# Column filtering moved out of the matmuls: per-tile column sums and differences on GpSimd, high parts on ScalarE, and a rebalanced unit schedule

A Trainium2 kernel in raw Bass, reviewed for correctness before it was run.

## The reference

~~~python
import numpy as np
import jax
import jax.numpy as jnp
def _softmax(x, axis=-1):
    return jax.nn.softmax(x, axis=axis)
def _gelu(x):
    return jax.nn.gelu(x, approximate=True)
def _silu(x):
    return jax.nn.silu(x)
def _sigmoid(x):
    return jax.nn.sigmoid(x)
def _layernorm(x, axis=-1, eps=1e-5):
    m = jnp.mean(x, axis=axis, keepdims=True)
    v = jnp.var(x, axis=axis, keepdims=True)
    return (x - m) / jnp.sqrt(v + eps)
def _scatter_add(tgt, idx, src, axis=0):
    return tgt.at[idx].add(src)
def _segment_sum(src, seg, n):
    return jax.ops.segment_sum(src, seg, n)
kernel_name = 'mk_conv_seq_d2_conv_nchw16_4f304d'
def setup_inputs(seed: int = 0):
    np.random.seed(seed)
    _w = jnp.asarray
    def _rec_inputs():
        import jax
        import jax.numpy as jnp
        _gk = jax.random.key(seed)
        x = 0.0002103 + 1 * jax.random.normal(jax.random.fold_in(_gk, 1), (8, 16, 512, 512), jnp.float32)
        return x
    x = _rec_inputs()
    def _L0_conv_setup():
        import jax, jax.numpy as jnp
        import numpy as np
        SOBEL_X = jnp.array([[-1.0, 0.0, 1.0], [-2.0, 0.0, 2.0], [-1.0, 0.0, 1.0]], dtype=jnp.float32) / 8.0
        SOBEL_Y = jnp.array([[-1.0, -2.0, -1.0], [0.0, 0.0, 0.0], [1.0, 2.0, 1.0]], dtype=jnp.float32) / 8.0
        TIME_STEPS = 10
        DT = 0.01
        EPS = 1e-06
        def _dwconv(u, k2d):
            C = u.shape[1]
            k = jnp.broadcast_to(k2d[None, None], (C, 1, 3, 3))
            return jax.lax.conv_general_dilated(u, k, window_strides=(1, 1), padding=((1, 1), (1, 1)), dimension_numbers=('NCHW', 'OIHW', 'NCHW'), feature_group_count=C)
        def _derivs(u):
            ux = _dwconv(u, SOBEL_X)
            uy = _dwconv(u, SOBEL_Y)
            uxx = _dwconv(ux, SOBEL_X)
            uxy = _dwconv(ux, SOBEL_Y)
            uyy = _dwconv(uy, SOBEL_Y)
            c = lambda t: jnp.clip(t, -10.0, 10.0)
            return (c(ux), c(uy), c(uxx), c(uxy), c(uyy))
        key = jax.random.key(seed)
        x = jax.random.normal(key, (8, 16, 512, 512), dtype=jnp.float32)
        return {'x': x, 'alpha_param': jnp.float32(0.1), 'beta_param': jnp.float32(0.01)}
    _L0_conv_all = _L0_conv_setup()
    _L0_conv_in = {k: v for k, v in _L0_conv_all.items() if k in ('alpha_param', 'beta_param', )}
    del _L0_conv_all
    def _L1_conv_setup():
        import jax, jax.numpy as jnp
        import numpy as np
        SOBEL_X = jnp.array([[-1.0, 0.0, 1.0], [-2.0, 0.0, 2.0], [-1.0, 0.0, 1.0]], dtype=jnp.float32) / 8.0
        SOBEL_Y = jnp.array([[-1.0, -2.0, -1.0], [0.0, 0.0, 0.0], [1.0, 2.0, 1.0]], dtype=jnp.float32) / 8.0
        TIME_STEPS = 10
        DT = 0.01
        EPS = 1e-06
        def _dwconv(u, k2d):
            C = u.shape[1]
            k = jnp.broadcast_to(k2d[None, None], (C, 1, 3, 3))
            return jax.lax.conv_general_dilated(u, k, window_strides=(1, 1), padding=((1, 1), (1, 1)), dimension_numbers=('NCHW', 'OIHW', 'NCHW'), feature_group_count=C)
        def _derivs(u):
            ux = _dwconv(u, SOBEL_X)
            uy = _dwconv(u, SOBEL_Y)
            uxx = _dwconv(ux, SOBEL_X)
            uxy = _dwconv(ux, SOBEL_Y)
            uyy = _dwconv(uy, SOBEL_Y)
            c = lambda t: jnp.clip(t, -10.0, 10.0)
            return (c(ux), c(uy), c(uxx), c(uxy), c(uyy))
        key = jax.random.key(seed)
        x = jax.random.normal(key, (8, 16, 512, 512), dtype=jnp.float32)
        return {'x': x, 'alpha_param': jnp.float32(0.1), 'beta_param': jnp.float32(0.01)}
    _L1_conv_all = _L1_conv_setup()
    _L1_conv_in = {k: v for k, v in _L1_conv_all.items() if k in ('alpha_param', 'beta_param', )}
    del _L1_conv_all
    return {
        "x": x,
        "L0_conv_alpha_param": _L0_conv_in["alpha_param"],
        "L0_conv_beta_param": _L0_conv_in["beta_param"],
        "L1_conv_alpha_param": _L1_conv_in["alpha_param"],
        "L1_conv_beta_param": _L1_conv_in["beta_param"],
    }
def reference(x, L0_conv_alpha_param, L0_conv_beta_param, L1_conv_alpha_param, L1_conv_beta_param):
    import jax
    import jax.numpy as jnp
    def _L0_conv_ref(x, alpha_param, beta_param):
        import jax, jax.numpy as jnp
        import numpy as np
        SOBEL_X = jnp.array([[-1.0, 0.0, 1.0], [-2.0, 0.0, 2.0], [-1.0, 0.0, 1.0]], dtype=jnp.float32) / 8.0
        SOBEL_Y = jnp.array([[-1.0, -2.0, -1.0], [0.0, 0.0, 0.0], [1.0, 2.0, 1.0]], dtype=jnp.float32) / 8.0
        TIME_STEPS = 10
        DT = 0.01
        EPS = 1e-06
        def _dwconv(u, k2d):
            C = u.shape[1]
            k = jnp.broadcast_to(k2d[None, None], (C, 1, 3, 3))
            return jax.lax.conv_general_dilated(u, k, window_strides=(1, 1), padding=((1, 1), (1, 1)), dimension_numbers=('NCHW', 'OIHW', 'NCHW'), feature_group_count=C)
        def _derivs(u):
            ux = _dwconv(u, SOBEL_X)
            uy = _dwconv(u, SOBEL_Y)
            uxx = _dwconv(ux, SOBEL_X)
            uxy = _dwconv(ux, SOBEL_Y)
            uyy = _dwconv(uy, SOBEL_Y)
            c = lambda t: jnp.clip(t, -10.0, 10.0)
            return (c(ux), c(uy), c(uxx), c(uxy), c(uyy))
        alpha = jnp.abs(alpha_param)
        beta = jnp.abs(beta_param)
        def step(u, _):
            ux, uy, uxx, uxy, uyy = _derivs(u)
            g2 = ux * ux + uy * uy
            denK = jnp.maximum(1.0 + g2, EPS)
            K = jnp.clip((uxx * uyy - uxy * uxy) / (denK * denK + EPS), -5.0, 5.0)
            denH = jnp.sqrt(1.0 + g2 + EPS)
            H = ((1.0 + uy * uy) * uxx - 2.0 * ux * uy * uxy + (1.0 + ux * ux) * uyy) / (2.0 * denH ** 3 + EPS)
            H = jnp.clip(H, -5.0, 5.0)
            diff = jnp.clip(alpha * K + beta * H, -1.0, 1.0)
            u = u + DT * diff
            u = jnp.pad(u[:, :, 1:-1, 1:-1], ((0, 0), (0, 0), (1, 1), (1, 1)), mode='edge')
            return (u, None)
        u, _ = jax.lax.scan(step, x, None, length=TIME_STEPS)
        return 0.7 * u + 0.3 * x
    def _L1_conv_ref(x, alpha_param, beta_param):
        import jax, jax.numpy as jnp
        import numpy as np
        SOBEL_X = jnp.array([[-1.0, 0.0, 1.0], [-2.0, 0.0, 2.0], [-1.0, 0.0, 1.0]], dtype=jnp.float32) / 8.0
        SOBEL_Y = jnp.array([[-1.0, -2.0, -1.0], [0.0, 0.0, 0.0], [1.0, 2.0, 1.0]], dtype=jnp.float32) / 8.0
        TIME_STEPS = 10
        DT = 0.01
        EPS = 1e-06
        def _dwconv(u, k2d):
            C = u.shape[1]
            k = jnp.broadcast_to(k2d[None, None], (C, 1, 3, 3))
            return jax.lax.conv_general_dilated(u, k, window_strides=(1, 1), padding=((1, 1), (1, 1)), dimension_numbers=('NCHW', 'OIHW', 'NCHW'), feature_group_count=C)
        def _derivs(u):
            ux = _dwconv(u, SOBEL_X)
            uy = _dwconv(u, SOBEL_Y)
            uxx = _dwconv(ux, SOBEL_X)
            uxy = _dwconv(ux, SOBEL_Y)
            uyy = _dwconv(uy, SOBEL_Y)
            c = lambda t: jnp.clip(t, -10.0, 10.0)
            return (c(ux), c(uy), c(uxx), c(uxy), c(uyy))
        alpha = jnp.abs(alpha_param)
        beta = jnp.abs(beta_param)
        def step(u, _):
            ux, uy, uxx, uxy, uyy = _derivs(u)
            g2 = ux * ux + uy * uy
            denK = jnp.maximum(1.0 + g2, EPS)
            K = jnp.clip((uxx * uyy - uxy * uxy) / (denK * denK + EPS), -5.0, 5.0)
            denH = jnp.sqrt(1.0 + g2 + EPS)
            H = ((1.0 + uy * uy) * uxx - 2.0 * ux * uy * uxy + (1.0 + ux * ux) * uyy) / (2.0 * denH ** 3 + EPS)
            H = jnp.clip(H, -5.0, 5.0)
            diff = jnp.clip(alpha * K + beta * H, -1.0, 1.0)
            u = u + DT * diff
            u = jnp.pad(u[:, :, 1:-1, 1:-1], ((0, 0), (0, 0), (1, 1), (1, 1)), mode='edge')
            return (u, None)
        u, _ = jax.lax.scan(step, x, None, length=TIME_STEPS)
        return 0.7 * u + 0.3 * x
    def _gn(v, G=8, eps=1e-5):
        B_, C_, H_, W_ = v.shape
        g = v.reshape(B_, G, C_ // G, H_, W_)
        m = jnp.mean(g, axis=(2, 3, 4), keepdims=True)
        s = jnp.var(g, axis=(2, 3, 4), keepdims=True)
        return ((g - m) / jnp.sqrt(s + eps)).reshape(v.shape)
    def _ln_c(v, eps=1e-6):
        m = jnp.mean(v, axis=1, keepdims=True)
        s = jnp.var(v, axis=1, keepdims=True)
        return (v - m) / jnp.sqrt(s + eps)
    def _ln_t(v, eps=1e-5):
        m = jnp.mean(v, axis=-1, keepdims=True)
        s = jnp.var(v, axis=-1, keepdims=True)
        return (v - m) / jnp.sqrt(s + eps)
    def _to_tokens(v):
        B_, C_, H_, W_ = v.shape
        return v.reshape(B_, C_, H_ * W_).transpose(0, 2, 1)
    def _from_tokens(t, like):
        B_, C_, H_, W_ = like.shape
        return t.transpose(0, 2, 1).reshape(B_, C_, H_, W_)
    x = _L0_conv_ref(x, L0_conv_alpha_param, L0_conv_beta_param)
    x = _L1_conv_ref(x, L1_conv_alpha_param, L1_conv_beta_param)
    return x
_drawn_inputs = setup_inputs
def setup_inputs(seed=0):
    import zlib
    import numpy as np
    out = dict(_drawn_inputs(seed))
    spreads = {}
    factors = {}
    for name, (base, spread) in spreads.items():
        noise = np.random.default_rng([zlib.crc32(name.encode()), seed]).standard_normal(out[name].shape)
        drawn = base * np.exp(spread * noise) if base else spread * noise
        out[name] = jnp.asarray(drawn.astype(out[name].dtype))
    for name, factor in factors.items():
        out[name] = (out[name] * factor).astype(out[name].dtype)
    return out
~~~

## The kernel before

This version passed the check below.

~~~python
from contextlib import ExitStack
import concourse.bass as bass
from concourse import mybir
ALU = mybir.AluOpType
ACT = mybir.ActivationFunctionType
F32 = mybir.dt.float32
F32R = mybir.dt.float32r
I32 = mybir.dt.int32
AX = mybir.AxisListType
P = 128
IMAGES = 8
STRIDE = 124
CLASSES = 4
TAIL_ROWS = P // IMAGES
UNIT = 3
PAD = 2
STEPS = 10
LAYERS = 2
DT = 0.01
EPS = 1e-6
LN2 = 0.6931471805599453
SAFE_MAX = 9.7
SMOOTH = {-1: 1, 0: 2, 1: 1}
SLOPE = {-1: -1, 1: 1}
SMOOTH2 = {-2: 1, -1: 4, 0: 6, 1: 4, 2: 1}
SMOOTH_SLOPE = {-2: -1, -1: -2, 1: 2, 2: 1}
SLOPE2 = {-2: 1, 0: -2, 2: 1}
FIELDS = {
    "b": (SLOPE, SMOOTH, 1 / 8),
    "r": (SLOPE2, SMOOTH2, 1 / 64),
    "a": (SMOOTH, SLOPE, 1 / 8),
    "q": (SMOOTH_SLOPE, SMOOTH_SLOPE, 1 / 64),
    "p": (SMOOTH2, SLOPE2, 1 / 64),
}
BANDS = [(f, w) for f, (_, cols, _) in FIELDS.items() for w in sorted(set(cols.values()))]
def curvature_flow(nc, x, alphas, betas, out):
    n_images, rows, cols = x.shape
    groups = n_images // IMAGES
    slots = CLASSES * IMAGES + 1
    tail = slots - 1
    units = slots // UNIT
    layer_units = units * STEPS
    width = cols + 2 * PAD
    tail_row = STRIDE * CLASSES
    assert slots % UNIT == 0 and units % 2 == 1 and layer_units % 2 == 0
    assert tail_row + TAIL_ROWS == rows and n_images % IMAGES == 0
    saved = nc.dram_tensor("layer_input", (P, slots, cols), F32).ap()
    with ExitStack() as ctx:
        def sb(name, shape, dt=F32):
            return ctx.enter_context(nc.sbuf_tensor(name, shape, dt))
        def sem(name):
            return ctx.enter_context(nc.semaphore(name))
        U = sb("state", [P, slots, width])
        HI = [sb(f"state_hi{i}", [P, UNIT, width], F32R) for i in range(2)]
        LO = [sb(f"state_lo{i}", [P, UNIT, width], F32R) for i in range(2)]
        W = sb("bands", [P, 2, len(BANDS), P], F32R)
        base = sb("bases", [P, 2, len(FIELDS), P])
        kinds = ["bs", "bb", "rs", "aa", "qq", "g", "rk"]
        work = sb("work", [P, 2 * len(kinds) * UNIT, cols])
        buf = {k: [work[:, (2 * i + h) * UNIT:(2 * i + h + 1) * UNIT, :] for h in range(2)]
               for i, k in enumerate(kinds)}
        BS, BB, RS, AA, QQ, G, RK = (buf[k] for k in kinds)
        stage = work[:, 0:slots, :]
        params = sb("params", [P, 4])
        factor = sb("factors", [P, LAYERS, 6])
        cur = sb("factors_of_layer", [P, 6])
        peak = sb("peaks", [P, CLASSES + 1])
        peak_all = sb("peaks_of_all_rows", [P, CLASSES + 1])
        peak1 = sb("peak", [P, 1])
        clip_flag = sb("clip_flag", [P, 1], I32)
        def bank(name):
            return ctx.enter_context(nc.psum_tensor(name, [P, cols], F32))
        PB, PR = [bank("ps_b")] * 2, [bank("ps_r")] * 2
        PA, PQ, PP = ([bank(f"ps_{f}{i}") for i in range(2)] for f in "aqp")
        PS = {"b": PB, "r": PR, "a": PA, "q": PQ, "p": PP}
        zeroed = sem("zeroed")
        based = sem("based")
        banded = sem("banded")
        params_in = sem("params_in")
        setup = sem("setup")
        loading = sem("loading")
        loaded = sem("loaded")
        peaked = sem("peaked")
        peak_reduced = sem("peak_reduced")
        flag_made = sem("flag_made")
        factors_set = sem("factors_set")
        staging = sem("staging")
        staged = sem("staged")
        scaled = sem("scaled")
        blended = sem("blended")
        storing = sem("storing")
        state_saved = sem("state_saved")
        hi_made = sem("hi_made")
        split_made = sem("split_made")
        ready = {f: sem(f"{f}_ready") for f in FIELDS}
        clipped = sem("clipped")
        b_read, r_read = sem("b_read"), sem("r_read")
        a_squared, q_squared = sem("a_squared"), sem("q_squared")
        a_read, q_read, p_read = sem("a_read"), sem("q_read"), sem("p_read")
        g_made = sem("g_made")
        t1_made, t2_made = sem("t1_made"), sem("t2_made")
        k_numer = sem("k_numer")
        d_squared, k_logged, k_recip = sem("d_squared"), sem("k_logged"), sem("k_recip")
        h_logged, h_powered, h_logged2, h_recip = (sem(n) for n in ("h_logged", "h_powered", "h_logged2", "h_recip"))
        h_sum1, h_numer = sem("h_sum1"), sem("h_numer")
        k_scaled, k_clipped = sem("k_scaled"), sem("k_clipped")
        h_scaled, h_clipped = sem("h_scaled"), sem("h_clipped")
        d_summed, d_clipped = sem("d_summed"), sem("d_clipped")
        added, updated = sem("added"), sem("updated")
        moving = sem("moving")
        exchanged = sem("exchanged")
        SPLIT0 = 4
        BANK1, BANK2 = 1, 2
        BUF = 2
        EXCH = units - 3
        block = ctx.enter_context(nc.Block())
        @block.sync
        def _(sp):
            for n, v in enumerate([*alphas, *betas]):
                sp.dma_start(params[:, n:n + 1], v.partition_broadcast(P)).then_inc(params_in, 16)
            sp.sem_inc(exchanged, EXCH)
            sp.sem_inc(state_saved, 1)
            sp.wait_ge(zeroed, 2)
            def exchange(m, s0):
                n = 0
                def move(dst, src):
                    nonlocal n
                    sp.dma_start(dst, src).then_inc(moving, 16)
                    n += 1
                if m < 3:
                    k = min(UNIT, IMAGES - UNIT * m)
                    move(U[0:1, s0:s0 + k, :], U[1:2, s0:s0 + k, :])
                if m == 2:
                    move(U[126:128, 0:1, :], U[2:4, IMAGES:IMAGES + 1, :])
                if m >= 3:
                    k = min(UNIT, tail - UNIT * m)
                    up = s0 - IMAGES
                    move(U[126:128, bass.ds(up, k), :], U[2:4, bass.ds(s0, k), :])
                    down = s0 - 1
                    move(U[0:2, bass.ds(down, UNIT), :], U[124:126, bass.ds(down - IMAGES, UNIT), :])
                if m == units - 1:
                    for i in range(IMAGES):
                        t0, s = TAIL_ROWS * i, tail - IMAGES + i
                        move(U[t0:t0 + 2, tail, :], U[124:126, s, :])
                        move(U[126:128, s, :], U[t0 + 2:t0 + 4, tail, :])
                    move(U[TAIL_ROWS - 1:P:TAIL_ROWS, tail, :], U[TAIL_ROWS - 2:P:TAIL_ROWS, tail, :])
                sp.wait_ge(moving, 16 * n)
                sp.sem_clear(moving)
                sp.sem_inc(exchanged, 1)
            def all_steps(layer_no):
                with sp.Fori(0, STEPS) as step:
                    first = layer_no * layer_units + step * units
                    for m in range(3):
                        sp.wait_ge(updated, first + (m + 1 + BUF))
                        exchange(m, UNIT * m)
                    with sp.Fori(3, units - 1) as m:
                        sp.wait_ge(updated, first + m + (1 + BUF))
                        exchange(3, m * UNIT)
                    sp.wait_ge(updated, first + (units + BUF))
                    exchange(units - 1, UNIT * (units - 1))
            with sp.Fori(0, groups) as g:
                im0 = g * IMAGES
                def image_rows(dst, src, own):
                    pairs = []
                    for c in range(CLASSES):
                        lo, hi = (0 if c == 0 else 2, P - 2) if own else (0, P)
                        pairs.append((dst[lo:hi, c * IMAGES:(c + 1) * IMAGES, :],
                                      src[bass.ds(im0, IMAGES), c * STRIDE + lo:c * STRIDE + hi, :].rearrange("i r c -> r i c")))
                    lo = 2 if own else 0
                    for i in range(IMAGES):
                        pairs.append((dst[TAIL_ROWS * i + lo:TAIL_ROWS * (i + 1), tail, :],
                                      src[im0 + i, tail_row + lo:rows, :]))
                    return pairs
                data = U[:, :, PAD:PAD + cols]
                pairs = image_rows(data, x, False)
                for a, b in pairs:
                    sp.dma_start(a, b).then_inc(loading, 16)
                sp.wait_ge(loading, 16 * len(pairs))
                sp.sem_clear(loading)
                sp.sem_inc(loaded, 1)
                for layer in range(LAYERS):
                    all_steps(g * LAYERS + layer)
                    pairs = image_rows(stage, x, False) if layer == 0 else [(stage, saved)]
                    for a, b in pairs:
                        sp.dma_start(a, b).then_inc(staging, 16)
                    sp.wait_ge(staging, 16 * len(pairs))
                    sp.sem_clear(staging)
                    sp.sem_inc(staged, 1)
                    sp.wait_ge(blended, (g * LAYERS + layer) * (CLASSES + 1) + (CLASSES + 2))
                    pairs = [(saved, data)] if layer == 0 else [(b, a) for a, b in image_rows(data, out, True)]
                    for a, b in pairs:
                        sp.dma_start(a, b).then_inc(storing, 16)
                    sp.wait_ge(storing, 16 * len(pairs))
                    sp.sem_clear(storing)
                    sp.sem_inc(state_saved, 1)
        @block.gpsimd
        def _(pool):
            pool.memset(U[:, :, 0:PAD], 0.0).then_inc(zeroed, 1)
            pool.memset(U[:, :, PAD + cols:width], 0.0).then_inc(zeroed, 1)
            pool.wait_ge(zeroed, 2)
            pool.sem_inc(k_numer, BUF)
            pool.sem_inc(updated, BUF)
            count = 0
            def chain(ins):
                nonlocal count
                ins.then_inc(based, 1)
                count += 1
                pool.wait_ge(based, count)
            for f, (taps, _, scale) in enumerate(FIELDS.values()):
                m = base[:, 0, f, :]
                chain(pool.memset(m, 0.0))
                for d, tap in taps.items():
                    chain(pool.affine_select(out=m, in_=m, compare_op=ALU.not_equal, fill=tap * scale, base=-d,
                                             pattern=[[-1, P]], channel_multiplier=1))
                blocks = base[:, 1, f, :].rearrange("p (b c) -> p b c", b=IMAGES)
                chain(pool.affine_select(out=blocks, in_=m.rearrange("p (b c) -> p b c", b=IMAGES),
                                         compare_op=ALU.is_ge, fill=0.0, base=0,
                                         pattern=[[-TAIL_ROWS, IMAGES], [0, TAIL_ROWS]], channel_multiplier=1))
                chain(pool.affine_select(out=blocks, in_=blocks,
                                         compare_op=ALU.is_ge, fill=0.0, base=TAIL_ROWS - 1,
                                         pattern=[[TAIL_ROWS, IMAGES], [0, TAIL_ROWS]], channel_multiplier=-1))
            def slots_of(k):
                return (k % units) * UNIT
            def split(n, h):
                s = slots_of(n)
                u = U[:, bass.ds(s, UNIT), :]
                pool.wait_ge(exchanged, n + 1)
                pool.wait_ge(ready["p"], n * UNIT + (SPLIT0 - UNIT))
                pool.tensor_copy(HI[h][:], u).then_inc(hi_made, 1)
                pool.wait_ge(hi_made, n + 1)
                pool.tensor_tensor(LO[h][:], u, HI[h][:].bitcast(F32), ALU.subtract).then_inc(split_made, 1)
            def k_numerator(n, h):
                pool.wait_ge(p_read, n * UNIT + (UNIT + BANK2))
                pool.tensor_tensor(RS[h], RS[h], QQ[h], ALU.subtract).then_inc(k_numer, 1)
            def update(n, h):
                s = slots_of(n)
                inner = U[:, bass.ds(s, UNIT), PAD + 1:PAD + cols - 1]
                pool.wait_ge(d_clipped, n + 1)
                pool.tensor_tensor(inner, inner, RK[h][:, :, 1:cols - 1], ALU.add).then_inc(added, 1)
                pool.wait_ge(added, n + 1)
                pool.tensor_copy(U[:, bass.ds(s, UNIT), PAD:PAD + cols:cols - 1],
                                 U[:, bass.ds(s, UNIT), PAD + 1:PAD + cols - 1:cols - 3]).then_inc(updated, 1)
            with pool.Fori(0, groups) as g:
                pool.wait_ge(loaded, g + 1)
                pool.wait_ge(peaked, (g + 1) * (CLASSES + 1))
                pool.partition_all_reduce(peak_all[:], peak[:], P, bass.bass_isa.ReduceOp.max).then_inc(peak_reduced, 1)
                with pool.Fori(0, LAYERS) as layer:
                    n0 = (g * LAYERS + layer) * layer_units
                    pool.wait_ge(blended, (g * LAYERS + layer) * (CLASSES + 1) + 1)
                    split(n0, 0)
                    split(n0 + 1, 1)
                    k_numerator(n0, 0)
                    split(n0 + 2, 0)
                    pool.wait_ge(state_saved, g * LAYERS + layer + 1)
                    with pool.Fori(n0 + 2, n0 + (layer_units - 2), 2) as k:
                        for h in range(2):
                            k_numerator(k + (h - 1), 1 - h)
                            update(k + (h - 2), h)
                            split(k + (h + 1), 1 - h)
                    k = n0 + layer_units
                    k_numerator(k - 3, 1)
                    update(k - 4, 0)
                    split(k - 1, 1)
                    k_numerator(k - 2, 0)
                    update(k - 3, 1)
                    k_numerator(k - 1, 1)
                    update(k - 2, 0)
                    update(k - 1, 1)
        @block.tensor
        def _(pe):
            pe.wait_ge(banded, 2)
            pe.sem_inc(ready["p"], SPLIT0)
            bank_free = {"b": b_read, "r": r_read, "a": a_read, "q": q_read, "p": p_read}
            def unit(n, h, last):
                pe.wait_ge(split_made, n + 1)
                for j in range(UNIT):
                    kind = 1 if last and j == UNIT - 1 else 0
                    t = n * UNIT + j
                    half = (h + j) % 2
                    for f, (_, taps, _) in FIELDS.items():
                        pe.wait_ge(bank_free[f], t + 1)
                        ps = PS[f][half]
                        parts = [(d, w, part[h]) for d, w in taps.items() for part in (HI, LO)]
                        for i, (d, w, part) in enumerate(parts):
                            mm = pe.matmul(ps[:], W[:, kind, BANDS.index((f, w)), :],
                                           part[:, j, PAD + d:PAD + d + cols],
                                           start=(i == 0), stop=(i == len(parts) - 1))
                        mm.then_inc(ready[f], 1)
            with pe.Fori(0, groups * LAYERS * layer_units, 2 * units) as n0:
                with pe.Fori(n0, n0 + (units - 1), 2) as n:
                    unit(n, 0, False)
                    unit(n + 1, 1, False)
                unit(n0 + (units - 1), 0, True)
                with pe.Fori(n0 + units, n0 + (2 * units - 1), 2) as n:
                    unit(n, 1, False)
                    unit(n + 1, 0, False)
                unit(n0 + (2 * units - 1), 1, True)
        @block.scalar
        def _(act):
            act.preload_act_table_set("natural_log_exp_and_others")
            act.sem_inc(b_read, BANK1)
            act.sem_inc(r_read, BANK1)
            def squares(n, h, j, clip):
                t = n * UNIT + j
                half = (h + j) % 2
                if clip:
                    act.wait_ge(clipped, t + 1)
                else:
                    act.wait_ge(ready["b"], t + 1)
                if j == 0:
                    act.wait_ge(h_scaled, n + 1)
                act.activation(BS[h][:, j, :], PS["b"][half][:], ACT.Copy)
                act.activation(BB[h][:, j, :], PS["b"][half][:], ACT.Square).then_inc(b_read, 1)
                if not clip:
                    act.wait_ge(ready["r"], t + 1)
                if j == 0:
                    act.wait_ge(d_summed, n + 1)
                act.activation(RS[h][:, j, :], PS["r"][half][:], ACT.Copy).then_inc(r_read, 1)
                if not clip:
                    act.wait_ge(ready["a"], t + 1)
                act.activation(AA[h][:, j, :], PS["a"][half][:], ACT.Square).then_inc(a_squared, 1)
                if not clip:
                    act.wait_ge(ready["q"], t + 1)
                if j == 0:
                    act.wait_ge(k_numer, n + 1)
                act.activation(QQ[h][:, j, :], PS["q"][half][:], ACT.Square).then_inc(q_squared, 1)
            def k_chain(n, h, i):
                if i == 0:
                    act.wait_ge(g_made, n * UNIT + UNIT)
                    act.wait_ge(updated, n + 1)
                    act.activation(RK[h], G[h], ACT.Square, bias=1.0).then_inc(d_squared, 1)
                if i == 1:
                    act.wait_ge(d_squared, n + 1)
                    act.activation(RK[h], RK[h], ACT.Ln, bias=EPS).then_inc(k_logged, 1)
                if i == 2:
                    act.wait_ge(k_logged, n + 1)
                    act.activation(RK[h], RK[h], ACT.Exp, scale=-1.0).then_inc(k_recip, 1)
            def h_chain(n, h, i):
                if i == 0:
                    act.wait_ge(d_squared, n + 1)
                    act.activation(G[h], G[h], ACT.Ln, bias=1.0 + EPS).then_inc(h_logged, 1)
                if i == 1:
                    act.wait_ge(h_logged, n + 1)
                    act.activation(G[h], G[h], ACT.Exp, scale=1.5, bias=LN2).then_inc(h_powered, 1)
                if i == 2:
                    act.wait_ge(h_powered, n + 1)
                    act.activation(G[h], G[h], ACT.Ln, bias=EPS).then_inc(h_logged2, 1)
                if i == 3:
                    act.wait_ge(h_logged2, n + 1)
                    act.activation(G[h], G[h], ACT.Exp, scale=-1.0).then_inc(h_recip, 1)
            def unit(n, h, clip):
                squares(n, h, 0, clip)
                k_chain(n - 1, 1 - h, 0)
                k_chain(n - 1, 1 - h, 1)
                h_chain(n - 1, 1 - h, 0)
                squares(n, h, 1, clip)
                k_chain(n - 1, 1 - h, 2)
                h_chain(n - 1, 1 - h, 1)
                h_chain(n - 1, 1 - h, 2)
                squares(n, h, 2, clip)
                h_chain(n - 1, 1 - h, 3)
            def layer_steps(n0, clip):
                for j in range(UNIT):
                    squares(n0, 0, j, clip)
                with act.Fori(n0 + 1, n0 + (layer_units - 1), 2) as n:
                    unit(n, 1, clip)
                    unit(n + 1, 0, clip)
                unit(n0 + (layer_units - 1), 1, clip)
                for i in range(3):
                    k_chain(n0 + (layer_units - 1), 1, i)
                for i in range(4):
                    h_chain(n0 + (layer_units - 1), 1, i)
            with act.Fori(0, groups) as g:
                act.wait_ge(flag_made, g + 1)
                clips = act.value_load(clip_flag[0:1, 0:1], min_val=0, max_val=1)
                with act.Fori(0, LAYERS) as layer:
                    n0 = (g * LAYERS + layer) * layer_units
                    with act.If(clips == 0):
                        layer_steps(n0, False)
                    with act.Else():
                        layer_steps(n0, True)
                    act.wait_ge(staged, g * LAYERS + layer + 1)
                    for c in range(CLASSES + 1):
                        part = stage[:, c * IMAGES:min((c + 1) * IMAGES, slots), :]
                        act.activation(part, part, ACT.Copy, scale=0.3).then_inc(scaled, 1)
        @block.vector
        def _(dve):
            for s, v in ((a_read, BANK2), (q_read, BANK2), (p_read, BANK2), (h_scaled, BUF), (d_summed, BUF)):
                dve.sem_inc(s, v)
            dve.wait_ge(based, sum(len(t[0]) + 3 for t in FIELDS.values()))
            for kind in range(2):
                for i, (f, w) in enumerate(BANDS):
                    last = dve.tensor_scalar(W[:, kind, i, :], base[:, kind, list(FIELDS).index(f), :], float(w), None, ALU.mult)
                last.then_inc(banded, 1)
            dve.wait_ge(params_in, 16 * 2 * LAYERS)
            dve.scalar_tensor_tensor(out=peak[:, 0:4], in0=params[:], scalar=-1.0, in1=params[:],
                                     op0=ALU.mult, op1=ALU.max).then_inc(setup, 1)
            dve.wait_ge(setup, 1)
            for layer in range(LAYERS):
                for i in range(2):
                    for j, v in enumerate((DT, 5 * DT, -5 * DT)):
                        last = dve.tensor_scalar(factor[:, layer, 3 * i + j:3 * i + j + 1],
                                                 peak[:, i * LAYERS + layer:i * LAYERS + layer + 1], v, None, ALU.mult)
            last.then_inc(setup, 1)
            dve.wait_ge(setup, 2)
            dve.sem_inc(blended, 1)
            def products(n, h, j, clip):
                t = n * UNIT + j
                half = (h + j) % 2
                if clip:
                    for f in FIELDS:
                        dve.wait_ge(ready[f], t + (1 + SPLIT0 if f == "p" else 1))
                        last = dve.tensor_scalar(PS[f][half][:], PS[f][half][:], 10.0, -10.0, ALU.min, ALU.max)
                    last.then_inc(clipped, 1)
                bs, bb, rs, aa, gg = (x[h][:, j, :] for x in (BS, BB, RS, AA, G))
                dve.wait_ge(a_squared, t + 1)
                dve.tensor_tensor(bs, PS["a"][half][:], bs, ALU.mult).then_inc(a_read, 1)
                dve.tensor_tensor(gg, aa, bb, ALU.add).then_inc(g_made, 1)
                dve.wait_ge(q_squared, t + 1)
                dve.wait_ge(a_read, t + (1 + BANK2))
                dve.scalar_tensor_tensor(out=bs, in0=bs, scalar=-2.0, in1=PS["q"][half][:],
                                         op0=ALU.mult, op1=ALU.mult).then_inc(q_read, 1)
                dve.scalar_tensor_tensor(out=aa, in0=aa, scalar=1.0, in1=rs, op0=ALU.add, op1=ALU.mult).then_inc(t2_made, 1)
                dve.wait_ge(ready["p"], t + (1 + SPLIT0))
                dve.scalar_tensor_tensor(out=bb, in0=bb, scalar=1.0, in1=PS["p"][half][:],
                                         op0=ALU.add, op1=ALU.mult).then_inc(t1_made, 1)
                dve.tensor_tensor(rs, PS["p"][half][:], rs, ALU.mult).then_inc(p_read, 1)
            def finish(n, h, i):
                if i == 0:
                    dve.wait_ge(t2_made, n * UNIT + UNIT)
                    dve.wait_ge(t1_made, n * UNIT + UNIT)
                    dve.tensor_tensor(BB[h], BB[h], AA[h], ALU.add).then_inc(h_sum1, 1)
                if i == 1:
                    dve.wait_ge(k_numer, n + (1 + BUF))
                    dve.wait_ge(k_recip, n + 1)
                    dve.scalar_tensor_tensor(out=RS[h], in0=RS[h], scalar=cur[:, 0:1], in1=RK[h],
                                             op0=ALU.mult, op1=ALU.mult).then_inc(k_scaled, 1)
                    dve.wait_ge(h_sum1, n + 1)
                    dve.tensor_tensor(BB[h], BB[h], BS[h], ALU.add).then_inc(h_numer, 1)
                    dve.wait_ge(k_scaled, n + 1)
                    dve.tensor_scalar(RS[h], RS[h], cur[:, 1:2], cur[:, 2:3], ALU.min, ALU.max).then_inc(k_clipped, 1)
                if i == 2:
                    dve.wait_ge(h_numer, n + 1)
                    dve.wait_ge(h_recip, n + 1)
                    dve.scalar_tensor_tensor(out=RK[h], in0=BB[h], scalar=cur[:, 3:4], in1=G[h],
                                             op0=ALU.mult, op1=ALU.mult).then_inc(h_scaled, 1)
                    dve.wait_ge(h_scaled, n + (1 + BUF))
                    dve.tensor_scalar(RK[h], RK[h], cur[:, 4:5], cur[:, 5:6], ALU.min, ALU.max).then_inc(h_clipped, 1)
                    dve.wait_ge(h_clipped, n + 1)
                    dve.wait_ge(k_clipped, n + 1)
                    dve.tensor_tensor(RK[h], RK[h], RS[h], ALU.add).then_inc(d_summed, 1)
                    dve.wait_ge(d_summed, n + (1 + BUF))
                    dve.tensor_scalar(RK[h], RK[h], DT, -DT, ALU.min, ALU.max).then_inc(d_clipped, 1)
            def unit(n, h, clip):
                for j in range(UNIT):
                    products(n, h, j, clip)
                    finish(n - 1, 1 - h, j)
            def layer_steps(n0, clip):
                for j in range(UNIT):
                    products(n0, 0, j, clip)
                with dve.Fori(n0 + 1, n0 + (layer_units - 1), 2) as n:
                    unit(n, 1, clip)
                    unit(n + 1, 0, clip)
                unit(n0 + (layer_units - 1), 1, clip)
                for i in range(3):
                    finish(n0 + (layer_units - 1), 1, i)
                if not clip:
                    dve.sem_inc(clipped, layer_units * UNIT)
            with dve.Fori(0, groups) as g:
                dve.wait_ge(loaded, g + 1)
                for c in range(CLASSES + 1):
                    dve.tensor_reduce(peak[:, c:c + 1], U[:, c * IMAGES:min((c + 1) * IMAGES, slots), :], AX.XY, ALU.max,
                                      apply_absolute_value=True).then_inc(peaked, 1)
                dve.wait_ge(peak_reduced, g + 1)
                dve.tensor_reduce(peak1[:], peak_all[:], AX.X, ALU.max).then_inc(setup, 1)
                dve.wait_ge(setup, g + 3)
                dve.tensor_scalar(clip_flag[:], peak1[:], SAFE_MAX, None, ALU.is_gt).then_inc(flag_made, 1)
                dve.wait_ge(flag_made, g + 1)
                clips = dve.value_load(clip_flag[0:1, 0:1], min_val=0, max_val=1)
                with dve.Fori(0, LAYERS) as layer:
                    n0 = (g * LAYERS + layer) * layer_units
                    dve.tensor_copy(cur[:], factor[:, layer, :]).then_inc(factors_set, 1)
                    dve.wait_ge(factors_set, g * LAYERS + layer + 1)
                    with dve.If(clips == 0):
                        layer_steps(n0, False)
                    with dve.Else():
                        layer_steps(n0, True)
                    for c in range(CLASSES + 1):
                        s0, s1 = c * IMAGES, min((c + 1) * IMAGES, slots)
                        part = U[:, s0:s1, PAD:PAD + cols]
                        dve.wait_ge(scaled, (g * LAYERS + layer) * (CLASSES + 1) + (c + 1))
                        dve.scalar_tensor_tensor(out=part, in0=part, scalar=0.7, in1=stage[:, s0:s1, :],
                                                 op0=ALU.mult, op1=ALU.add).then_inc(blended, 1)
def kernel(x, L0_conv_alpha_param, L0_conv_beta_param, L1_conv_alpha_param, L1_conv_beta_param):
    import numpy as _np
    import concourse.bacc as _bacc
    from concourse import mybir as _mybir
    from concourse.bass_utils import run_bass_kernel_spmd as _run
    nc = _bacc.Bacc("TRN2", target_bir_lowering=False, num_devices=1)
    x = _np.ascontiguousarray(x)
    images = x.reshape((-1,) + x.shape[2:])
    arrays = {"x": images}
    for name, v in (("alpha0", L0_conv_alpha_param), ("alpha1", L1_conv_alpha_param),
                    ("beta0", L0_conv_beta_param), ("beta1", L1_conv_beta_param)):
        arrays[name] = _np.ascontiguousarray(v).reshape(1)
    f32 = _mybir.dt.float32
    aps = {n: nc.dram_tensor(n, a.shape, f32, kind="ExternalInput").ap() for n, a in arrays.items()}
    out = nc.dram_tensor("out", images.shape, f32, kind="ExternalOutput").ap()
    curvature_flow(nc, aps["x"], [aps["alpha0"], aps["alpha1"]], [aps["beta0"], aps["beta1"]], out)
    r = _run(nc, [arrays], core_ids=[0])
    return r.results[0]["out"].reshape(x.shape)
~~~

## The change

The change factors the horizontal taps, so that each row tile is first filtered into a smooth signal v (1, 2, 1) and a difference signal d (-1, 0, 1). The five stencils then need only one to three column taps each, which cuts the matmuls per tile from 34 to 18. GpSimd computes v, d and the low parts, and ScalarE makes the rounded float32r high parts two tiles ahead of the tile it is squaring. The K numerator subtraction moves from GpSimd to VectorE to balance the load.

~~~diff
--- before.py
+++ after.py
@@ -19,21 +19,22 @@
 DT = 0.01
 EPS = 1e-6
 LN2 = 0.6931471805599453
 SAFE_MAX = 9.7
+ONE = {0: 1}
 SMOOTH = {-1: 1, 0: 2, 1: 1}
 SLOPE = {-1: -1, 1: 1}
 SMOOTH2 = {-2: 1, -1: 4, 0: 6, 1: 4, 2: 1}
 SMOOTH_SLOPE = {-2: -1, -1: -2, 1: 2, 2: 1}
 SLOPE2 = {-2: 1, 0: -2, 2: 1}
 FIELDS = {
-    "b": (SLOPE, SMOOTH, 1 / 8),
-    "r": (SLOPE2, SMOOTH2, 1 / 64),
-    "a": (SMOOTH, SLOPE, 1 / 8),
-    "q": (SMOOTH_SLOPE, SMOOTH_SLOPE, 1 / 64),
-    "p": (SMOOTH2, SLOPE2, 1 / 64),
+    "b": (SLOPE, "v", ONE, 1 / 8),
+    "r": (SLOPE2, "v", SMOOTH, 1 / 64),
+    "a": (SMOOTH, "d", ONE, 1 / 8),
+    "q": (SMOOTH_SLOPE, "v", SLOPE, 1 / 64),
+    "p": (SMOOTH2, "d", SLOPE, 1 / 64),
 }
-BANDS = [(f, w) for f, (_, cols, _) in FIELDS.items() for w in sorted(set(cols.values()))]
+BANDS = [(f, w) for f, (_, _, cols, _) in FIELDS.items() for w in sorted(set(cols.values()))]
 def curvature_flow(nc, x, alphas, betas, out):
     n_images, rows, cols = x.shape
     groups = n_images // IMAGES
     slots = CLASSES * IMAGES + 1
@@ -50,10 +51,13 @@
             return ctx.enter_context(nc.sbuf_tensor(name, shape, dt))
         def sem(name):
             return ctx.enter_context(nc.semaphore(name))
         U = sb("state", [P, slots, width])
-        HI = [sb(f"state_hi{i}", [P, UNIT, width], F32R) for i in range(2)]
-        LO = [sb(f"state_lo{i}", [P, UNIT, width], F32R) for i in range(2)]
+        wide = cols + 2
+        pair = sb("pair_sums", [P, wide + 1])
+        VD = {x: [sb(f"{x}{i}", [P, wide]) for i in range(2)] for x in "vd"}
+        HI = {x: sb(f"{x}_hi", [P, UNIT, wide], F32R) for x in "vd"}
+        LO = {x: sb(f"{x}_lo", [P, UNIT, wide], F32R) for x in "vd"}
         W = sb("bands", [P, 2, len(BANDS), P], F32R)
         base = sb("bases", [P, 2, len(FIELDS), P])
         kinds = ["bs", "bb", "rs", "aa", "qq", "g", "rk"]
         work = sb("work", [P, 2 * len(kinds) * UNIT, cols])
@@ -89,10 +93,12 @@
         scaled = sem("scaled")
         blended = sem("blended")
         storing = sem("storing")
         state_saved = sem("state_saved")
+        pair_made = sem("pair_made")
+        vd_made = sem("vd_made")
         hi_made = sem("hi_made")
-        split_made = sem("split_made")
+        lo_made = sem("lo_made")
         ready = {f: sem(f"{f}_ready") for f in FIELDS}
         clipped = sem("clipped")
         b_read, r_read = sem("b_read"), sem("r_read")
         a_squared, q_squared = sem("a_squared"), sem("q_squared")
@@ -108,9 +114,9 @@
         d_summed, d_clipped = sem("d_summed"), sem("d_clipped")
         added, updated = sem("added"), sem("updated")
         moving = sem("moving")
         exchanged = sem("exchanged")
-        SPLIT0 = 4
+        SPLIT0 = 3
         BANK1, BANK2 = 1, 2
         BUF = 2
         EXCH = units - 3
         block = ctx.enter_context(nc.Block())
@@ -197,17 +203,16 @@
         def _(pool):
             pool.memset(U[:, :, 0:PAD], 0.0).then_inc(zeroed, 1)
             pool.memset(U[:, :, PAD + cols:width], 0.0).then_inc(zeroed, 1)
             pool.wait_ge(zeroed, 2)
-            pool.sem_inc(k_numer, BUF)
             pool.sem_inc(updated, BUF)
             count = 0
             def chain(ins):
                 nonlocal count
                 ins.then_inc(based, 1)
                 count += 1
                 pool.wait_ge(based, count)
-            for f, (taps, _, scale) in enumerate(FIELDS.values()):
+            for f, (taps, _, _, scale) in enumerate(FIELDS.values()):
                 m = base[:, 0, f, :]
                 chain(pool.memset(m, 0.0))
                 for d, tap in taps.items():
                     chain(pool.affine_select(out=m, in_=m, compare_op=ALU.not_equal, fill=tap * scale, base=-d,
@@ -220,19 +225,36 @@
                                          compare_op=ALU.is_ge, fill=0.0, base=TAIL_ROWS - 1,
                                          pattern=[[TAIL_ROWS, IMAGES], [0, TAIL_ROWS]], channel_multiplier=-1))
             def slots_of(k):
                 return (k % units) * UNIT
-            def split(n, h):
-                s = slots_of(n)
-                u = U[:, bass.ds(s, UNIT), :]
-                pool.wait_ge(exchanged, n + 1)
-                pool.wait_ge(ready["p"], n * UNIT + (SPLIT0 - UNIT))
-                pool.tensor_copy(HI[h][:], u).then_inc(hi_made, 1)
-                pool.wait_ge(hi_made, n + 1)
-                pool.tensor_tensor(LO[h][:], u, HI[h][:].bitcast(F32), ALU.subtract).then_inc(split_made, 1)
-            def k_numerator(n, h):
-                pool.wait_ge(p_read, n * UNIT + (UNIT + BANK2))
-                pool.tensor_tensor(RS[h], RS[h], QQ[h], ALU.subtract).then_inc(k_numer, 1)
+            def filter_columns(n, h, j):
+                t = n * UNIT + j
+                s = slots_of(n) + j
+                if j == 0:
+                    pool.wait_ge(exchanged, n + 1)
+                def u(start, count):
+                    return U[:, bass.ds(s, 1), start:start + count].rearrange("p a c -> p (a c)")
+                v, d = VD["v"][(h + j) % 2], VD["d"][(h + j) % 2]
+                pool.tensor_tensor(pair[:], u(0, wide + 1), u(1, wide + 1), ALU.add).then_inc(pair_made, 1)
+                pool.tensor_tensor(d[:], u(2, wide), u(0, wide), ALU.subtract).then_inc(vd_made, 1)
+                pool.wait_ge(pair_made, t + 1)
+                pool.tensor_tensor(v[:], pair[:, 0:wide], pair[:, 1:wide + 1], ALU.add).then_inc(vd_made, 1)
+            def low_parts(n, h, j):
+                pool.wait_ge(hi_made, n * UNIT + (j + 1))
+                for x in "vd":
+                    pool.tensor_tensor(LO[x][:, j, :], VD[x][(h + j) % 2][:], HI[x][:, j, :].bitcast(F32),
+                                       ALU.subtract).then_inc(lo_made, 1)
+            def unit(k, h, with_update, last=False):
+                filter_columns(k, h, 2)
+                low_parts(k, h, 1)
+                if not last:
+                    filter_columns(k + 1, 1 - h, 0)
+                low_parts(k, h, 2)
+                if with_update:
+                    update(k - 2, h)
+                if not last:
+                    filter_columns(k + 1, 1 - h, 1)
+                    low_parts(k + 1, 1 - h, 0)
             def update(n, h):
                 s = slots_of(n)
                 inner = U[:, bass.ds(s, UNIT), PAD + 1:PAD + cols - 1]
                 pool.wait_ge(d_clipped, n + 1)
@@ -246,45 +268,39 @@
                 pool.partition_all_reduce(peak_all[:], peak[:], P, bass.bass_isa.ReduceOp.max).then_inc(peak_reduced, 1)
                 with pool.Fori(0, LAYERS) as layer:
                     n0 = (g * LAYERS + layer) * layer_units
                     pool.wait_ge(blended, (g * LAYERS + layer) * (CLASSES + 1) + 1)
-                    split(n0, 0)
-                    split(n0 + 1, 1)
-                    k_numerator(n0, 0)
-                    split(n0 + 2, 0)
+                    filter_columns(n0, 0, 0)
+                    filter_columns(n0, 0, 1)
+                    low_parts(n0, 0, 0)
+                    unit(n0, 0, False)
+                    unit(n0 + 1, 1, False)
                     pool.wait_ge(state_saved, g * LAYERS + layer + 1)
                     with pool.Fori(n0 + 2, n0 + (layer_units - 2), 2) as k:
-                        for h in range(2):
-                            k_numerator(k + (h - 1), 1 - h)
-                            update(k + (h - 2), h)
-                            split(k + (h + 1), 1 - h)
-                    k = n0 + layer_units
-                    k_numerator(k - 3, 1)
-                    update(k - 4, 0)
-                    split(k - 1, 1)
-                    k_numerator(k - 2, 0)
-                    update(k - 3, 1)
-                    k_numerator(k - 1, 1)
-                    update(k - 2, 0)
-                    update(k - 1, 1)
+                        unit(k, 0, True)
+                        unit(k + 1, 1, True)
+                    unit(n0 + (layer_units - 2), 0, True)
+                    unit(n0 + (layer_units - 1), 1, True, last=True)
+                    update(n0 + (layer_units - 2), 0)
+                    update(n0 + (layer_units - 1), 1)
         @block.tensor
         def _(pe):
             pe.wait_ge(banded, 2)
             pe.sem_inc(ready["p"], SPLIT0)
             bank_free = {"b": b_read, "r": r_read, "a": a_read, "q": q_read, "p": p_read}
             def unit(n, h, last):
-                pe.wait_ge(split_made, n + 1)
                 for j in range(UNIT):
                     kind = 1 if last and j == UNIT - 1 else 0
                     t = n * UNIT + j
+                    pe.wait_ge(lo_made, t * 2 + 2)
                     half = (h + j) % 2
-                    for f, (_, taps, _) in FIELDS.items():
+                    for f, (_, x, taps, _) in FIELDS.items():
                         pe.wait_ge(bank_free[f], t + 1)
                         ps = PS[f][half]
-                        parts = [(d, w, part[h]) for d, w in taps.items() for part in (HI, LO)]
+                        parts = [(d, w, part[x]) for d, w in taps.items() for part in (HI, LO)]
                         for i, (d, w, part) in enumerate(parts):
                             mm = pe.matmul(ps[:], W[:, kind, BANDS.index((f, w)), :],
-                                           part[:, j, PAD + d:PAD + d + cols],
+                                           part[:, j, 1 + d:1 + d + cols],
                                            start=(i == 0), stop=(i == len(parts) - 1))
                         mm.then_inc(ready[f], 1)
             with pe.Fori(0, groups * LAYERS * layer_units, 2 * units) as n0:
                 with pe.Fori(n0, n0 + (units - 1), 2) as n:
@@ -323,8 +339,13 @@
                     act.wait_ge(ready["q"], t + 1)
                 if j == 0:
                     act.wait_ge(k_numer, n + 1)
                 act.activation(QQ[h][:, j, :], PS["q"][half][:], ACT.Square).then_inc(q_squared, 1)
+            def high_parts(t, h, j):
+                act.wait_ge(vd_made, t * 2 + 2)
+                act.wait_ge(ready["p"], t + (SPLIT0 - UNIT + 1))
+                act.activation(HI["v"][:, j, :], VD["v"][(h + j) % 2][:], ACT.Copy)
+                act.activation(HI["d"][:, j, :], VD["d"][(h + j) % 2][:], ACT.Copy).then_inc(hi_made, 1)
             def k_chain(n, h, i):
                 if i == 0:
                     act.wait_ge(g_made, n * UNIT + UNIT)
                     act.wait_ge(updated, n + 1)
@@ -347,26 +368,35 @@
                     act.activation(G[h], G[h], ACT.Ln, bias=EPS).then_inc(h_logged2, 1)
                 if i == 3:
                     act.wait_ge(h_logged2, n + 1)
                     act.activation(G[h], G[h], ACT.Exp, scale=-1.0).then_inc(h_recip, 1)
-            def unit(n, h, clip):
-                squares(n, h, 0, clip)
+            def slot(n, h, j, clip, last=False):
+                squares(n, h, j, clip)
+                t = n * UNIT + (j + 2)
+                if j == 0:
+                    high_parts(t, h, 2)
+                elif not last:
+                    high_parts(t, 1 - h, j - 1)
+            def unit(n, h, clip, last=False):
+                slot(n, h, 0, clip, last)
                 k_chain(n - 1, 1 - h, 0)
                 k_chain(n - 1, 1 - h, 1)
                 h_chain(n - 1, 1 - h, 0)
-                squares(n, h, 1, clip)
+                slot(n, h, 1, clip, last)
                 k_chain(n - 1, 1 - h, 2)
                 h_chain(n - 1, 1 - h, 1)
                 h_chain(n - 1, 1 - h, 2)
-                squares(n, h, 2, clip)
+                slot(n, h, 2, clip, last)
                 h_chain(n - 1, 1 - h, 3)
             def layer_steps(n0, clip):
+                high_parts(n0 * UNIT, 0, 0)
+                high_parts(n0 * UNIT + 1, 0, 1)
                 for j in range(UNIT):
-                    squares(n0, 0, j, clip)
+                    slot(n0, 0, j, clip)
                 with act.Fori(n0 + 1, n0 + (layer_units - 1), 2) as n:
                     unit(n, 1, clip)
                     unit(n + 1, 0, clip)
-                unit(n0 + (layer_units - 1), 1, clip)
+                unit(n0 + (layer_units - 1), 1, clip, last=True)
                 for i in range(3):
                     k_chain(n0 + (layer_units - 1), 1, i)
                 for i in range(4):
                     h_chain(n0 + (layer_units - 1), 1, i)
@@ -384,9 +414,9 @@
                         part = stage[:, c * IMAGES:min((c + 1) * IMAGES, slots), :]
                         act.activation(part, part, ACT.Copy, scale=0.3).then_inc(scaled, 1)
         @block.vector
         def _(dve):
-            for s, v in ((a_read, BANK2), (q_read, BANK2), (p_read, BANK2), (h_scaled, BUF), (d_summed, BUF)):
+            for s, v in ((a_read, BANK2), (q_read, BANK2), (p_read, BANK2), (h_scaled, BUF), (d_summed, BUF), (k_numer, BUF)):
                 dve.sem_inc(s, v)
             dve.wait_ge(based, sum(len(t[0]) + 3 for t in FIELDS.values()))
             for kind in range(2):
                 for i, (f, w) in enumerate(BANDS):
@@ -429,8 +459,10 @@
                 if i == 0:
                     dve.wait_ge(t2_made, n * UNIT + UNIT)
                     dve.wait_ge(t1_made, n * UNIT + UNIT)
                     dve.tensor_tensor(BB[h], BB[h], AA[h], ALU.add).then_inc(h_sum1, 1)
+                    dve.wait_ge(p_read, n * UNIT + (UNIT + BANK2))
+                    dve.tensor_tensor(RS[h], RS[h], QQ[h], ALU.subtract).then_inc(k_numer, 1)
                 if i == 1:
                     dve.wait_ge(k_numer, n + (1 + BUF))
                     dve.wait_ge(k_recip, n + 1)
                     dve.scalar_tensor_tensor(out=RS[h], in0=RS[h], scalar=cur[:, 0:1], in1=RK[h],
~~~

## The check

The check is the build for the chip, then a run in the instruction-level simulator with its race detector on. The run must end, and the outputs must be finite and agree with the reference within bounds. The ways it can end:

A. it passes
B. a data race: two accesses to the same memory (SBUF, PSUM or DRAM) that nothing orders, a PSUM bank conflict among them
C. a semaphore race: a wait that different increments can meet, or an increment or clear that is not ordered with a wait and can change what the wait sees
D. deadlock or hang: instructions wait on each other for ever, whether the build finds the cycle, the simulator stops, or the run times out
E. NaN or inf turns up in an output or on the way
F. wrong values: finite, but they differ from the reference by more than the check allows
G. a read of memory that was never written or still holds another tile's data, or an access out of bounds
H. the build refuses the kernel: no space, an operand or instruction that the hardware rules do not allow, or a check of the builder such as low-precision accumulation
I. the chip stops the program with an error

## The review, before the run

**Stencil algebra.** `SMOOTH2` is 1,2,1 convolved with itself, so v with `SMOOTH` gives "r". v with `SLOPE` gives -1,-2,0,2,1, which is `SMOOTH_SLOPE`. d with `SLOPE` gives 1,0,-2,0,1, which is `SLOPE2`. "b" and "a" use v and d directly.

v[i] and d[i] are centred on U column i+1, and data column c sits at c+2. The slice `1 + d:1 + d + cols` is therefore right. The largest reads are `u(1, wide + 1)`, ending at 516 = `width`, and columns 2..514 of a 514-wide part. Border columns still differ from the reference and are still overwritten by the edge copy.

**Space and unpacking.** SBUF comes to about 202 KB per partition, below roughly 213 KB. `BANDS` shrinks to 8. Every `FIELDS` unpacking takes four items. The name `x` is rebound only in comprehensions and inner functions, so the DMA source stays intact.

**Tile order on GpSimd.** Writing F for `filter_columns` and L for `low_parts`, the order is F0 F1 L0 | F2 L1 F3 L2 F4 L3 | F5 L4 and so on. After F(t), `vd_made` is 2t+2; after L(t), `lo_made` is 2t+2. Both match their waits. ScalarE issues 2 + 3·109 + 1 = 330 high parts per layer, equal to 110·3.

**VD double buffer.** Index `(h + j) % 2` equals t mod 2. F(t+2) follows L(t) in GpSimd order. L(t) waited on `hi_made` ≥ t+1, so the ScalarE reads are over too.

**HI/LO, three slots.** `high_parts(t)` waits `ready["p"]` ≥ t + (3-3+1) = t+1. With `SPLIT0` = 3, that count means p of tile t-3 is done. That tile's matmuls waited for L(t-3), so every reader of slot j has finished. VectorE waits t+4 for p(t), which is also correct.

**`pair`.** It has one buffer. The read of the fresh value is guarded by `pair_made`. Except where an `update` stands between, the next tile's overwrite after the v add relies on GpSimd program order alone, on the same partitions. The old VectorE code relied on the same pattern: `gg = aa + bb`, then `aa` overwritten with no wait on `g_made`. By the Trainium skill's GPSIMD page, the unordered case is a read of partitions another core wrote; here each core keeps its own 16.

**K numerator.** VectorE waits `p_read` for all three tiles and has already waited `q_squared`. The initial `BUF` moved with the increments to VectorE. ScalarE's `k_numer` ≥ n+1 still means unit n-2 is done before QQ is rewritten.

**Deadlock, unit k.**
- L(k,1) needs the high part issued in ScalarE slot (k-1,2). The K chain before it needs only update(k-4).
- L(k,2) needs slot (k,0), whose squares need `h_scaled`, `d_summed` and `k_numer` of unit k-2. VectorE produces these in unit k-1.
- update(k-2) needs `d_clipped` of k-2, also from VectorE unit k-1, and all of those tiles are already split.
- F(k+1,0) needs `exchanged` ≥ k+2, which is exchange k-7. It needs update(k-7), and updates through k-3 are done.
- At the tail, updates 107, 108 and 109 are issued in order. The last K chain needs only 107.

**U.** All three F reads of a unit precede its update. A halo exchange writes only units already updated in that step. The `state_saved` wait still stands before the first update. The next layer's first F waits for all five `blended` increments of the previous layer.

**Numerics.** v and d add an fp32 rounding of about 1e-7. Even a lost low part would be damped by DT and alpha. Every byte of VD, HI and LO that is read was written first.

**Least trusted.** First is `rearrange("p a c -> p (a c)")` on a one-slot slice whose row stride (516) differs from its length (514 or 515). It is legal if a size-1 dimension may be merged. Second is the unfenced reuse of `pair` and VD on GpSimd. Semaphore totals double to about 21,000, which looks harmless.

Chances: A 80%, B 6%, C 2%, D 3%, E 1%, F 2%, G 1%, H 4%, I 1%.

Forecast: A.

## The result

The version failed with a data race.

~~~text
RaceCondition: Single-core race (core 0)
WRITE(pair_sums) without proper synchronization with prior op READ(pair_sums) which is Pool instruction #45, but this WRITE is only synchronized with Pool instructions through #43.
Prior Instruction I-631 :  PL TensorTensor wait:S[pair_made]>=R[Pool_tmp_628] out=[dt.float32@v0_set:[[514, 128], [1, 514]]] in=[dt.float32@pair_sums_set:[[515, 128], [1, 514]], dt.float32@pair_sums_set+1:[[515, 128], [1, 514]]] op=AluOpType.add  update:S[vd_made]++1
Current Instruction I-632 :  PL TensorTensor out=[dt.float32@pair_sums_set:[[515, 128], [1, 515]]] in=[dt.float32@state_set+516:[[17028, 128], [1, 515]], dt.float32@state_set+517:[[17028, 128], [1, 515]]] op=AluOpType.add  update:S[pair_made]++1
~~~

## The repair

A later version passed the same check. Against the failing version:

~~~diff
--- before.py
+++ after.py
@@ -53,7 +53,7 @@
             return ctx.enter_context(nc.semaphore(name))
         U = sb("state", [P, slots, width])
         wide = cols + 2
-        pair = sb("pair_sums", [P, wide + 1])
+        pair_sums = [sb(f"pair_sums{i}", [P, wide + 1]) for i in range(2)]
         VD = {x: [sb(f"{x}{i}", [P, wide]) for i in range(2)] for x in "vd"}
         HI = {x: sb(f"{x}_hi", [P, UNIT, wide], F32R) for x in "vd"}
         LO = {x: sb(f"{x}_lo", [P, UNIT, wide], F32R) for x in "vd"}
@@ -116,6 +116,7 @@
         moving = sem("moving")
         exchanged = sem("exchanged")
         SPLIT0 = 3
+        LOW0 = 4
         BANK1, BANK2 = 1, 2
         BUF = 2
         EXCH = units - 3
@@ -205,6 +206,7 @@
             pool.memset(U[:, :, PAD + cols:width], 0.0).then_inc(zeroed, 1)
             pool.wait_ge(zeroed, 2)
             pool.sem_inc(updated, BUF)
+            pool.sem_inc(lo_made, LOW0)
             count = 0
             def chain(ins):
                 nonlocal count
@@ -233,8 +235,9 @@
                     pool.wait_ge(exchanged, n + 1)
                 def u(start, count):
                     return U[:, bass.ds(s, 1), start:start + count].rearrange("p a c -> p (a c)")
-                v, d = VD["v"][(h + j) % 2], VD["d"][(h + j) % 2]
+                v, d, pair = VD["v"][(h + j) % 2], VD["d"][(h + j) % 2], pair_sums[(h + j) % 2]
                 pool.tensor_tensor(pair[:], u(0, wide + 1), u(1, wide + 1), ALU.add).then_inc(pair_made, 1)
+                pool.wait_ge(lo_made, t * 2 + (2 + LOW0 - 4))
                 pool.tensor_tensor(d[:], u(2, wide), u(0, wide), ALU.subtract).then_inc(vd_made, 1)
                 pool.wait_ge(pair_made, t + 1)
                 pool.tensor_tensor(v[:], pair[:, 0:wide], pair[:, 1:wide + 1], ALU.add).then_inc(vd_made, 1)
@@ -291,7 +294,7 @@
                 for j in range(UNIT):
                     kind = 1 if last and j == UNIT - 1 else 0
                     t = n * UNIT + j
-                    pe.wait_ge(lo_made, t * 2 + 2)
+                    pe.wait_ge(lo_made, t * 2 + (2 + LOW0))
                     half = (h + j) % 2
                     for f, (_, x, taps, _) in FIELDS.items():
                         pe.wait_ge(bank_free[f], t + 1)
~~~

## Which parts matter

Each of these was run through the same check:

- only the part of the repair at lines 119 to 119 (from `BANK1, BANK2 = 1, 2`) of the failing version: failed with a data race, as before
- the repair without its part at lines 208 to 208 (from `count = 0`) of the failing version: deadlocked ("DeadlockException: Deadlock detected! / simulate(): machine quiescent with 8 timeline(s) still parked — deadlock: /   core 0 I-1149: parked on SemWait { wait: SyncWait { sync_type: semaphore, id: 120, ant_name: Some("lo_made"), wait_mode: sem_ge_reg, wait_value: None, wait_reg: Some("PE_tmp_1145") }, receive_overhead_ns: 12 }")
- the repair without its part at lines 294 to 294 (from `pe.wait_ge(lo_made, t * 2 + 2)`) of the failing version: read memory that it had not written, or went out of bounds ("RuntimeError: Attempt to read data for sbuf tensor v_hi (id: 13) accessed memory that's uninitialized")

## Why

**The fault.** `filter_columns` issues three GpSimd adds or subtracts per tile. The first writes `pair`, with `.then_inc(pair_made, 1)`. The second writes `d`. The third, after `pool.wait_ge(pair_made, t + 1)`, reads `pair` twice and writes `v`.

There is one buffer, `pair = sb("pair_sums", [P, wide + 1])`. The next tile starts by overwriting it, and, except where an `update` stands between, no wait for the previous tile's `v` add to finish is placed before that write.

**The message.** The prior instruction writes `v0`, so `(h + j) % 2` is 0. The current one reads `state_set+516`; a slot is 516 columns wide, so this is slot 1. The two have consecutive numbers, I-631 and I-632. That fits `filter_columns(n0, 0, 0)` followed by `filter_columns(n0, 0, 1)` at the head of the layer body. Inside `unit`, a `low_parts` call separates such calls.

The `v` add is Pool instruction #45. Two back in code order is the `pair` write, which fits #43. The last wait was met by that `pair` write, so Pool is known synchronised through #43. The `v` add's completion goes to `vd_made`, on which Pool never waits. Its read of `pair_sums` is therefore open when I-632 writes.

**What removes it.** The repair makes two `pair_sums` buffers and picks one by `(h + j) % 2`. Tile t then overwrites what tile t-2's `v` add read. F(t), the `filter_columns` of tile t, follows L(t-2), its `low_parts`. L(t-2) waited `hi_made` ≥ t-1, and ScalarE raised that only after `vd_made` ≥ 2(t-1), which counts the `v` add of t-2. So the ordering is real, not a silenced check.

**The rest of the repair.** The `lo_made` lines answer a neighbouring hazard in `VD`. F(t) overwrites `d`, which L(t-2) read on GpSimd, and at a unit's third tile, for example, no wait on that read's completion lay between them. The new wait asks for 2t + 2 with a seed of 4, that is 2(t-1) real increments: all low parts through t-2. It stands after the `pair` write and, at the reported spot, adds nothing between I-631 and I-632. By the code it cannot cure the printed race; not run alone.

**The runs of parts.**
- `LOW0 = 4` alone defines an unused constant, and the race stays.
- Without `pool.sem_inc(lo_made, LOW0)`, Pool's first `d` waits for `lo_made` ≥ 2. The only increments come from `low_parts`, later in Pool's own stream. Pool blocks itself, and the tensor engine is the one printed as parked on `lo_made`.
- Without the tensor engine's offset, its waits for t = 0 and t = 1 (2 and 4) are met by the seed. It reads `v_hi` before ScalarE writes it.

These two lines are therefore needed as companions of the new Pool wait, not as a cure for `pair_sums`.

**Not settled.** Doubling `pair_sums` alone was not run. By the code, the `d` overwrite would then be the next unordered pair on GpSimd. It is also unsettled why the checker accepted the similar VectorE reuse of `aa` in the version that passed: the engine differs, and one more instruction lies between there.

## On a chip

Nothing shown proves harm on a chip. The Trainium skill's GPSIMD page says a core starts instruction N+1 as soon as it finishes its own share of N, and that `tensor_tensor` keeps each core on its own 16 partitions, so this overwrite probably lands after the read. The hazard that page reports as measured is a read of partitions another core wrote; an overwrite after a read is not covered there.

## The review in hindsight

The review found the place and let it go. It wrote that the overwrite "relies on GpSimd program order alone, on the same partitions", then closed it with "The old VectorE code relied on the same pattern". In that precedent the overwriting instruction itself reads `aa` and writes it in place, while the `pair` write does not read `pair`. The review named no GpSimd precedent.

The passing version had the opposite evidence on GpSimd. `chain` waits after every step, `split` waits on `hi_made`, and `update` waits on `added`. No same-buffer pair there rested on issue order alone.

The GPSIMD page was also used beyond its reach. It names one unsafe case, which is no statement that the race detector accepts every other.

The `VD` paragraph made the same step with "F(t+2) follows L(t) in GpSimd order": that covers ScalarE's reads through `hi_made`, but not the reads by `low_parts` on GpSimd itself. The review listed this reuse as second least trusted, yet gave B only 6%.

## What to carry to other kernels

When a single scratch buffer is filled and drained by one engine's stream, look for a wait on the reader's completion before the next fill; a wait on the earlier writer does not cover the reader. Do not carry a precedent for unfenced reuse over from another engine: here GpSimd program order did not satisfy the race detector. When a semaphore is seeded so that early waits pass, shift every other wait on it by the same amount, or a consumer can run ahead into unwritten memory, as the run without the tensor engine's offset did.
